# A change to a kernel

A Trainium2 kernel in raw Bass. Each change is traced through the code before it is run; then its result is given, and at the end why.

## The inputs

From the reference program:

~~~python
kernel_name = 'mk_xattn_ffn_d1_seqx_r2_62bb82'
~~~

The reference program's inputs, by name, type and shape:

~~~text
x: float32 [2, 2048, 512]
ctx_1024: float32 [2, 128, 512]
L0_xattn_Wq: float32 [512, 512]
L0_xattn_Wkv: float32 [512, 1024]
L0_ffn_w_gate: float32 [1536, 512]
L0_ffn_w_up: float32 [1536, 512]
L0_ffn_w_down: float32 [512, 1536]
~~~

## The kernel

This version passes the check below. Parts that the changes do not touch are left out, as marked.

~~~python
from contextlib import ExitStack
import concourse.bass as bass
from concourse import mybir
P = 128
B, S, D = 2, 2048, 512
KV = 128
I = 1536
T = B * S
EPS = 1e-5
QMAX = 32767.0
TINY = 1e-12
BLK = 32
NG = T // 512
TI = 4
KC = D // P
OC = I // P
UPG = OC // 2
NU = NG * UPG
GPB = NG // B
UW = 1024
NBLK = OC * D // BLK
SCALE = float(D) ** -0.5
ROUND = 12582912.0
PV_LAG = TI + 3
X2_LAG = PV_LAG + 1
H_LAG = X2_LAG + TI + 3
W_SLOT = NG * TI + 4
WTOP = 2048.0
# ... lines 29 to 33 left out
ALU = mybir.AluOpType
ACT = mybir.ActivationFunctionType
AX = mybir.AxisListType
RMAX = bass.bass_isa.ReduceOp.max
def need(eng, sem, value):
    if isinstance(value, int) and value <= 0:
        return
    eng.wait_ge(sem, value)
def build(nc, x, ctx_in, wq_in, wkv_in, wg_in, wu_in, wd_in, out):
    x_v = x.rearrange("b (p j i) d -> b j p (i d)", p=P, j=GPB, i=TI)
    out_v = out.rearrange("b (p j i) d -> b j p (i d)", p=P, j=GPB, i=TI)
    gate_d = nc.dram_tensor("gate_park", [NU, P, UW], F32).ap()
    up_d = nc.dram_tensor("up_park", [NU, P, UW], F32).ap()
    x2_d = nc.dram_tensor("x2_park", [NG, P, TI * D], F32).ap()
    wd_d = nc.dram_tensor("wdown_park", [P, 12288], F16).ap()
    with ExitStack() as stack:
        def sem(name):
            return stack.enter_context(nc.semaphore(name))
        big = stack.enter_context(nc.sbuf_tensor("big", [P, 51200], F32))
        small = stack.enter_context(nc.sbuf_tensor("small", [P, 1840], F32))
        ps = stack.enter_context(nc.psum_tensor("ps", [P, 8, 512], F32))
        def part(start, words):
            return big[:, start:start + words]
        def cut(start, words):
            return small[:, start:start + words]
        X = part(0, 16384).rearrange("p (g i d) -> p g i d", g=NG, i=TI)
        XT = part(0, 16384).bitcast(F16).rearrange("p (g l k t) -> p g l k t", g=NG, l=2, k=KC)
        OT = part(0, 12288).bitcast(F16).rearrange("p (s l c t) -> p s l c t", s=2, l=2, c=OC)
        ring6 = part(12288, 4096).rearrange("p (s w) -> p s w", s=4)
        ring5 = part(6144, 6144).rearrange("p (s w) -> p s w", s=6)
        gate_s = part(4096, 2048).rearrange("p (s w) -> p s w", s=2)
        HT0 = 16384
        HT = part(HT0, 16384).rearrange("p (g k t) -> p g k t", g=NG, k=KC)
        cmean = part(HT0 + 2048, 128)
        ctx_sb = part(HT0 + 4096, 1024).rearrange("p (b d) -> p b d", b=B)
        ctxT = part(HT0 + 5120, 1024).rearrange("p (k b s) -> p k b s", k=KC, b=B)
        KT = part(HT0 + 6144, 1024).rearrange("p (k s) -> p k s", k=KC)
        Mraw = part(HT0 + 7168, 1024).rearrange("p (k s) -> p k s", k=KC)
        wkv = part(HT0 + 8192, 4096).rearrange("p (k n) -> p k n", k=KC)
        wqT = part(HT0 + 12288, 2048).rearrange("p (k n) -> p k n", k=KC)
        wq = part(HT0 + 14336, 2048).rearrange("p (k n) -> p k n", k=KC)
        gate_out = part(HT0, 2048).rearrange("p (s w) -> p s w", s=2)
        wd_prep = part(HT0 + 2048, 6144).bitcast(F16).rearrange("p (l c n) -> p l c n", l=2, c=OC)
        WG = part(32768, 6144).bitcast(F16).rearrange("p (l k o) -> p l k o", l=2, k=KC)
        WN = part(38912, 6144)
        U0 = 45056
        WU = part(U0, 6144).bitcast(F16).rearrange("p (l k o) -> p l k o", l=2, k=KC)
        WD = part(U0, 6144).bitcast(F16).rearrange("p (l c n) -> p l c n", l=2, c=OC)
        M = part(U0, 1024).rearrange("p (k b s) -> p k b s", k=KC, b=B)
        V = part(U0 + 1024, 1024).rearrange("p (b d) -> p b d", b=B)
        xTs = part(U0 + 2048, 1024).rearrange("p (s k t) -> p s k t", s=2, k=KC)
        Pe = part(U0 + 3072, 512).rearrange("p (i s) -> p i s", i=TI)
        PTs = part(U0 + 3584, 512).rearrange("p (i t) -> p i t", i=TI)
        h2 = part(U0 + 4096, 2048).rearrange("p (s d) -> p s d", s=4)
        hq = part(U0, 2048).bitcast(I16).rearrange("p (s w) -> p s w", s=2)
        Q = part(HT0, 24576).bitcast(I16).rearrange("p (u w) -> p u w", u=NU)
        up_out = part(40960, 2048).rearrange("p (s w) -> p s w", s=2)
        AHEAD = 4
        sweep_own = part(43008, 2048).rearrange("p (s w) -> p s w", s=2)
        sweep_early = part(36864, 4096).rearrange("p (s w) -> p s w", s=4)
        sweep_late = part(0, 4096).rearrange("p (s w) -> p s w", s=4)
        def gate_in(j, late):
            return sweep_own[:, j] if j < 2 else (sweep_late if late else sweep_early)[:, j - 2]
        def spare(v, k):
            return part((None, 0, 3072, 4096)[v // 12] + 512 * k, 512)
        def sig_int(v):
            return sigq if v % 2 == 0 or v < 12 else spare(v, 0).bitcast(U16)
        def magnitude(v):
            if v < 12:
                return aq[:, v % 2]
            return aq[:, v % 3] if v % 3 < 2 else spare(v, 1).bitcast(I16)
        qa5 = part(40960, 2048).bitcast(I16).rearrange("p (s w) -> p s w", s=4)
        qb5 = part(43008, 2048).bitcast(I16).rearrange("p (s w) -> p s w", s=4)
        qa = part(40960, 1024).bitcast(I16).rearrange("p (s w) -> p s w", s=2)
        qb = part(41984, 1024).bitcast(I16).rearrange("p (s w) -> p s w", s=2)
        x2_in = part(43008, 2048).rearrange("p (s w) -> p s w", s=2)
        bn = cut(0, 192).rearrange("p (n s) -> p n s", n=32)
        ve = cut(256, 32)
        rs1 = cut(288, 32)
        nmax = cut(320, 32)
        rsum = cut(352, 32)
        rinv = cut(384, 32)
        negm = cut(416, 32)
        xsum = cut(192, 32)
        ssq = cut(224, 32)
        rs2 = cut(448, 32)
        ve1 = cut(1504, 32)
        smax = cut(480, 32)
        mv = cut(1800, 16).rearrange("p (n s) -> p n s", n=8)
        half = cut(512, 32)
        bmax = cut(544, 192)
        binv = cut(736, 192)
        bscl = cut(928, 192)
        ident = cut(1120, 128)
        squares = cut(1248, 256).bitcast(mybir.dt.bfloat16)
        aq = cut(0, 1024).bitcast(I16).rearrange("p (s w) -> p s w", s=2)
        sigq = cut(1024, 512).bitcast(U16)
        hcol = cut(1544, 32)
        gcol = cut(1544, 48)
        ucol = cut(1592, 48)
        scol = cut(1640, 2)
        ocol = cut(1688, 21)
        sc = cut(1736, 64)
        names = ("hmx hall gmx gall umx uall smx sall omx oall wmx0 wall0 wmx1 wall1 wmx2 wall2 "
                 "pw0 pw1 pw2 rpw xs xinv fg gt gsc grc ginv fu usc uinv ut urc st ssc sinv src su ot osc "
                 "oinv orc oo fin0 fin").split()
        col = {n: sc[:, k:k + 1] for k, n in enumerate(names)}
        x_ld = [sem(f"x_ld{g}") for g in range(NG)]
        ctx_ld, wq_ld, wk_ld, wv_ld = sem("ctx_ld"), sem("wq_ld"), sem("wk_ld"), sem("wv_ld")
        wg_ld = [sem("wg_ld0"), sem("wg_ld1")]
        wn_ld = {m: sem(f"wn_ld{m}") for m in (1, 2)}
        consts = sem("consts")
        pro_mm, pro_ev, pro_c = sem("pro_mm"), sem("pro_ev"), sem("pro_c")
        ve1_d, rs1_d = sem("ve1_d"), sem("rs1_d")
        xt_mm, xt_ev, sc_mm, nmax_d, exp_d = sem("xt_mm"), sem("xt_ev"), sem("sc_mm"), sem("nmax_d"), sem("exp_d")
        smax_d, rinv_d = sem("smax_d"), sem("rinv_d")
# ... lines 150 to 175 left out
        def batch(g):
            return g // GPB
        @block.sync
        def _(sp):
# ... lines 180 to 182 left out
            for g in range(NG):
                sp.dma_start(X[:, g].rearrange("p i d -> p (i d)"), x_v[g // GPB, g % GPB]).then_inc(x_ld[g], 16)
                if g == 0:
                    sp.dma_start(wkv[:, :, D:2 * D],
# ... lines 187 to 197 left out
            def park_gate(g):
                for n in range(UPG):
                    sp.wait_ge(g_ev, g * UPG + n + 1)
                    sp.dma_start(gate_d[g * UPG + n], gate_out[:, n % 2]).then_inc(g_st[n % 2], 16)
# ... lines 202 to 210 left out
            def fetch_gate(v, j, late):
                need(sp, a_mx, v - 5)
                sp.dma_start(gate_in(j, late), gate_d[v]).then_inc(g_ld[j], 16)
# ... lines 214 to 218 left out
            def park_up(n, s):
                sp.wait_ge(u_ev, n + 1)
                sp.dma_start(up_d[n], up_out[:, s]).then_inc(u_st[s], 16)
            def group_a(g, last_late):
                for n in range(UPG):
                    park_up(g * UPG + n, n % 2)
                    for k in (2 * n + AHEAD, 2 * n + AHEAD + 1):
                        fetch_gate(12 * g + k, k % 6, last_late and k >= 12)
# ... lines 227 to 265 left out
            def fetch_x2(g, r):
                sp.dma_start(x2_in[:, r], x2_d[g, :, r * UW:(r + 1) * UW]).then_inc(x2_ld[r], 16)
            def store_out(b, j, g, r):
                sp.wait_ge(fin_d, 2 * g + r + 1)
                sp.dma_start(out_v[b, j, :, r * UW:(r + 1) * UW], x2_in[:, r]).then_inc(out_st[r], 16)
            def fetch_up(n, s):
                sp.wait_ge(uq_d, n - 3)
                sp.dma_start(ring6[:, s], up_d[n]).then_inc(r6_ld[s], 16)
# ... lines 274 to 282 left out
                for r in range(2):
                    sp.wait_ge(out_st[r], 16 * (s + 1))
                    fetch_x2(s + 1, r)
            with nc.sync.Fori(1, 3) as t:
                for s in range(2):
                    g = 2 * t + s
                    for n in range(UPG):
                        fetch_up((g + 2) * UPG + n, (s * UPG + n) % 4)
                    for r in range(2):
                        store_out(batch(g), g % GPB, g, r)
                    for r in range(2):
                        sp.wait_ge(out_st[r], 16 * (g + 1))
                        fetch_x2(g + 1, r)
            for g in range(NG - 2, NG):
                for r in range(2):
                    store_out(g // GPB, g % GPB, g, r)
                if g < NG - 1:
                    for r in range(2):
                        sp.wait_ge(out_st[r], 16 * (g + 1))
                        fetch_x2(g + 1, r)
            for r in range(2):
                sp.wait_ge(out_st[r], 16 * NG)
        @block.gpsimd
        def _(pool):
            nc.gpsimd.memset(ident, 0.0).then_inc(consts, 1)
            nc.gpsimd.memset(half, -0.5).then_inc(consts, 1)
            nc.gpsimd.memset(cmean, 1.0 / D).then_inc(consts, 1)
            pool.wait_ge(consts, 1)
            nc.gpsimd.affine_select(out=ident, in_=ident, compare_op=ALU.not_equal, fill=1.0, base=0,
                                    pattern=[[-1, P]], channel_multiplier=1).then_inc(consts, 1)
            pool.wait_ge(consts, 4)
            def rstd1(g):
                r = rs1[:, TI * g:TI * g + TI]
                pool.wait_ge(ve1_d, g + 1)
                nc.gpsimd.tensor_tensor(r, ve1[:, TI * g:TI * g + TI], half[:, TI * g:TI * g + TI],
                                        ALU.pow).then_inc(rs1_d, 1)
                pool.wait_ge(rs1_d, 2 * g + 1)
                nc.gpsimd.tensor_scalar(r, r, SCALE, 1.0, ALU.mult, ALU.mult).then_inc(rs1_d, 1)
            for g in range(2):
                rstd1(g)
            def all_max(k, src, dst):
                pool.wait_ge(col_max, k + 1)
                nc.gpsimd.partition_all_reduce(col[dst], col[src], P, RMAX).then_inc(col_all, 1)
            def quant_weights(at, blocks, base):
                w = WN[:, bass.ds(at * blocks * BLK, blocks * BLK)]
                wb = w.rearrange("p (n e) -> p n e", e=BLK)
                inv = binv[:, bass.ds(at * blocks, blocks)].unsqueeze(2).to_broadcast([P, blocks, BLK])
                scl = bscl[:, bass.ds(at * blocks, blocks)].unsqueeze(2).to_broadcast([P, blocks, BLK])
                nc.gpsimd.tensor_tensor(wb, wb, inv, ALU.mult).then_inc(w_inv, 1)
                pool.wait_ge(w_inv, base + at + 1)
                nc.gpsimd.tensor_scalar(w, w, ROUND, 1.0, ALU.add, ALU.mult).then_inc(w_rnd, 1)
                pool.wait_ge(w_rnd, 2 * base + 2 * at + 1)
                nc.gpsimd.tensor_scalar(w, w, -ROUND, 1.0, ALU.add, ALU.mult).then_inc(w_rnd, 1)
                pool.wait_ge(w_rnd, 2 * base + 2 * at + 2)
                nc.gpsimd.tensor_tensor(wb, wb, scl, ALU.mult).then_inc(w_deq, 1)
            def normalise(g):
                c = bass.ds(TI * g, TI)
                pool.wait_ge(ve2_d, g + 1)
                nc.gpsimd.tensor_tensor(rs2[:, c], ve[:, c], half[:, c], ALU.pow).then_inc(rs2_d, 1)
                pool.wait_ge(rs2_d, g + 1)
                for i in range(TI):
                    need(pool, ht_mm, TI * g + i - 3)
                    nc.gpsimd.tensor_scalar(h2[:, i], X[:, g, i], negm[:, bass.ds(TI * g + i, 1)],
                                            rs2[:, bass.ds(TI * g + i, 1)], ALU.add, ALU.mult).then_inc(h2_d, 1)
            all_max(0, "wmx0", "wall0")
            pool.wait_ge(w_blk, 1)
            quant_weights(0, NBLK // 8, 0)
            rstd1(2)
# ... lines 351 to 360 left out
            all_max(2, "wmx1", "wall1")
            pool.wait_ge(w_blk, 2)
            quant_weights(0, NBLK, 8)
            all_max(3, "wmx2", "wall2")
            pool.wait_ge(w_blk, 3)
            quant_weights(0, NBLK, 9)
            all_max(4, "gmx", "gall")
            pool.wait_ge(ginv_d, 1)
            pool.wait_ge(wd_st, 16)
            for s in range(2):
                pool.wait_ge(g_st[s], 16 * NU // 2)
            def gate_int(v):
                pool.wait_ge(g_ld[v % 6], 16 * (v // 6) + 16)
                if v >= 40:
                    pool.wait_ge(a_mx, 36)
                nc.gpsimd.tensor_scalar(Q[:, v], gate_in(v % 6, v >= 36), col["ginv"], 1.0,
                                        ALU.mult, ALU.mult).then_inc(q_d, 1)
            for v in range(NU):
                gate_int(v)
            all_max(5, "smx", "sall")
            pool.wait_ge(sinv_d, 1)
            pool.wait_ge(u_mm, 3 * UPG)
            for v in range(1, NU, 2):
                need(pool, b_d, v - 3)
                nc.gpsimd.tensor_scalar(gate_s[:, v // 2 % 2], Q[:, v], col["sinv"], 1.0,
                                        ALU.mult, ALU.mult).then_inc(gs_d, 1)
                pool.wait_ge(sig_d, NU + v + 1)
                nc.gpsimd.tensor_scalar(gate_in(v % 6, True).bitcast(I32), gate_in(v % 6, True), 65536.0, 1.0,
                                        ALU.mult, ALU.mult).then_inc(si_d, 1)
            all_max(6, "umx", "uall")
            pool.wait_ge(uinv_d, 1)
            for s in range(2):
                pool.wait_ge(u_st[s], 16 * NU // 2)
            for n in range(3, NU, 4):
                pool.wait_ge(r5_ld[n % 6], 16 * (n // 6) + 16)
                need(pool, o_mx, n - 3)
                nc.gpsimd.tensor_scalar(qa5[:, 3], ring5[:, n % 6], col["uinv"], 1.0, ALU.mult, ALU.mult).then_inc(pu_d, 1)
            all_max(7, "omx", "oall")
        @block.tensor
        def _(pe):
            def turn(dst, src):
                return nc.tensor.transpose(dst, src, ident)
            pe.wait_ge(consts, 4)
            pe.wait_ge(ctx_ld, 16)
            for b in range(B):
                for k in range(KC):
                    mm = turn(ps[:, b, k * P:(k + 1) * P], ctx_sb[:, b, k * P:(k + 1) * P])
                mm.then_inc(pro_mm, 1)
            pe.wait_ge(wq_ld, 16)
            for k in range(KC):
                for m in range(KC):
                    mm = turn(ps[:, 4 + k, m * P:(m + 1) * P], wq[:, k, m * P:(m + 1) * P])
                mm.then_inc(pro_mm, 1)
            pe.wait_ge(wk_ld, 16)
            pe.wait_ge(pro_ev, 2)
            for m in range(KC):
                for k in range(KC):
                    mm = nc.tensor.matmul(ps[:, 2 + m // 2, (m % 2) * 256:(m % 2) * 256 + 256],
                                          wkv[:, k, m * P:(m + 1) * P],
                                          ctxT[:, k].rearrange("p b s -> p (b s)"), start=(k == 0), stop=(k == KC - 1))
                if m % 2:
                    mm.then_inc(pro_mm, 1)
            def value(b):
                for k in range(KC):
                    mm = nc.tensor.matmul(ps[:, 4 + b], ctxT[:, k, b], wkv[:, k, D:2 * D],
                                          start=(k == 0), stop=(k == KC - 1))
                mm.then_inc(pro_mm, 1)
            pe.wait_ge(wv_ld, 16)
            pe.wait_ge(pro_ev, 6)
            value(0)
            pe.wait_ge(pro_ev, 8)
            for h in range(KC):
                for m in range(KC):
                    mm = nc.tensor.matmul(ps[:, 6 + h // 2, (h % 2) * 256:(h % 2) * 256 + 256],
                                          wqT[:, m, h * P:(h + 1) * P], KT[:, m],
                                          start=(m == 0), stop=(m == KC - 1))
                if h % 2:
                    mm.then_inc(pro_mm, 1)
            value(1)
            pe.wait_ge(pro_ev, 11)
            for k in range(KC):
                mm = nc.tensor.matmul(ps[:, 2, 0:256], cmean, Mraw[:, k], start=(k == 0), stop=(k == KC - 1))
            mm.then_inc(pro_mm, 1)
            NT = NG * TI
            def turn_x(n):
                need(pe, xt_ev, n - 1)
                for k in range(KC):
                    mm = turn(ps[:, n % 2, k * P:(k + 1) * P], X[:, n // TI, n % TI, k * P:(k + 1) * P])
                mm.then_inc(xt_mm, 1)
            def scores(n):
                g, i = n // TI, n % TI
                if i == 0:
                    need(pe, exp_d, TI * (g - 1))
                pe.wait_ge(xt_ev, n + 1)
                for k in range(KC):
                    mm = nc.tensor.matmul(ps[:, 2 + g % 2, i * P:(i + 1) * P], xTs[:, n % 2, k], M[:, k, batch(g)],
                                          start=(k == 0), stop=(k == KC - 1))
                mm.then_inc(sc_mm, 1)
            def turn_p(g):
                need(pe, pt_ev, g)
                for i in range(TI):
                    pe.wait_ge(exp_d, TI * g + i + 1)
                    mm = turn(ps[:, 4, i * P:(i + 1) * P], Pe[:, i])
                mm.then_inc(pt_mm, 1)
            def attend(n):
                pe.wait_ge(pt_ev, n // TI + 1)
                need(pe, x2_d_s, n - 1)
                nc.tensor.matmul(ps[:, 5 + n % 2], PTs[:, n % TI], V[:, batch(n // TI)],
                                 start=True, stop=True).then_inc(av_mm, 1)
            def turn_h(n):
                need(pe, ht_ev, n)
                pe.wait_ge(h2_d, n + 1)
                for k in range(KC):
                    mm = turn(ps[:, 7, k * P:(k + 1) * P], h2[:, n % 4, k * P:(k + 1) * P])
                mm.then_inc(ht_mm, 1)
            def turn_weights(m, c, bank, gap):
                if c == 0:
                    pe.wait_ge(w_deq, 8 + m)
                if c >= gap:
                    pe.wait_ge(wt_lo, m * OC + c - gap + 1)
                for k in range(KC):
                    at = k * I + c * P if m == 2 else c * D + k * P
                    mm = turn(ps[:, bank, k * P:(k + 1) * P], WN[:, at:at + P])
                mm.then_inc(wt_mm, 1)
            pe.wait_ge(x_ld[0], 16)
            turn_x(0)
            pe.wait_ge(pro_c, 1)
            pe.wait_ge(pro_ev, 12)
            for n in range(NT + H_LAG + 1):
                if n + 1 < NT:
                    turn_x(n + 1)
                if n < NT:
                    scores(n)
                if PV_LAG <= n < NT + PV_LAG:
                    attend(n - PV_LAG)
                if W_SLOT <= n < W_SLOT + OC:
                    if n == W_SLOT:
                        pe.wait_ge(xt_ev, NT)
                        pe.wait_ge(exp_d, NT)
                    turn_weights(0, n - W_SLOT, n % 4, 4)
                if n % TI == 2 and TI <= n < NT + TI:
                    turn_p(n // TI - 1)
                if H_LAG <= n < NT + H_LAG:
                    turn_h(n - H_LAG)
            def unit(w, g, n, done):
                for j in range(2):
                    o = (2 * n + j) * P
                    for k in range(KC):
                        if done is g_mm and isinstance(g, int) and g + n + j == 0:
                            pe.wait_ge(hlo_d, k + 1)
                        for a, b in ((0, 0), (1, 0), (0, 1)):
                            mm = nc.tensor.matmul(ps[:, 2 * (n % 2) + j], w[:, a, k, o:o + P], XT[:, g, b, k],
                                                  start=(k == 0 and a + b == 0), stop=(k == KC - 1 and b == 1))
                mm.then_inc(done, 1)
            def product(w, g, mm_sem, ev_sem, turned=None):
                for n in range(UPG):
                    need(pe, ev_sem, g * UPG + n - 1)
                    unit(w, g, n, mm_sem)
                    if turned is not None:
                        for c in (2 * n, 2 * n + 1):
                            turn_weights(turned, c, 4 + c % 4, 4)
            def gate(g, turned=None):
                if not (isinstance(g, int) and g == 0):
                    pe.wait_ge(hlo_d, g + KC)
                product(WG, g, g_mm, g_ev, turned)
            pe.wait_ge(wt_lo, OC)
            gate(0)
            with nc.tensor.Fori(1, 3) as g:
                gate(g)
            gate(3, 1)
            with nc.tensor.Fori(4, 6) as g:
                gate(g)
            gate(6, 2)
# ... lines 534 to 536 left out
            product(WU, 0, u_mm, u_ev)
            with nc.tensor.Fori(1, NG) as g:
                product(WU, g, u_mm, u_ev)
            def down(g, s):
                need(pe, fin_d, 2 * g - 2)
                for n in range(UPG):
# ... lines 543 to 545 left out
                    for i in range(TI):
                        for c in (2 * n, 2 * n + 1):
                            for a, b in ((0, 0), (0, 1), (1, 0)):
                                mm = nc.tensor.matmul(ps[:, 4 * s + i], OT[:, s, a, c, i * P:(i + 1) * P], WD[:, b, c],
                                                      start=(c == 0 and a + b == 0), stop=(c == OC - 1 and a == 1))
                        if n == UPG - 1 and i % 2:
                            mm.then_inc(dn_mm, 1)
            pe.wait_ge(wd_ld[0], 16)
            pe.wait_ge(u_ev, NU)
            down(0, 0)
            down(1, 1)
            with nc.tensor.Fori(1, NG // 2) as t:
                for s in range(2):
                    down(2 * t + s, s)
        @block.scalar
        def _(act):
            def copy(dst, src):
                return nc.scalar.activation(dst, src, ACT.Copy)
            for b in range(B):
                act.wait_ge(pro_mm, b + 1)
                copy(ctxT[:, :, b], ps[:, b].rearrange("p (k s) -> p k s", k=KC)).then_inc(pro_ev, 1)
            for k in range(KC):
                act.wait_ge(pro_mm, k + 3)
                copy(wqT[:, :, k * P:(k + 1) * P], ps[:, 4 + k].rearrange("p (m s) -> p m s", m=KC)).then_inc(pro_ev, 1)
            for m in range(2):
                act.wait_ge(pro_mm, m + 7)
                copy(KT[:, 2 * m:2 * m + 2], ps[:, 2 + m].rearrange("p (k s) -> p k s", k=2)).then_inc(pro_ev, 1)
            act.wait_ge(pro_mm, 9)
            copy(V[:, 0], ps[:, 4]).then_inc(pro_ev, 1)
            for m in range(2):
                act.wait_ge(pro_mm, m + 10)
                copy(Mraw[:, 2 * m:2 * m + 2], ps[:, 6 + m].rearrange("p (k s) -> p k s", k=2)).then_inc(pro_ev, 1)
            act.wait_ge(pro_mm, 12)
            copy(V[:, 1], ps[:, 5]).then_inc(pro_ev, 1)
            NT = NG * TI
            def take_xT(n):
                act.wait_ge(xt_mm, n + 1)
                need(act, sc_mm, n - 1)
                copy(xTs[:, n % 2], ps[:, n % 2].rearrange("p (k t) -> p k t", k=KC)).then_inc(xt_ev, 1)
            def exps(n):
                g, i = n // TI, n % TI
                act.wait_ge(nmax_d, g + 1)
                need(act, pt_mm, g)
                nc.scalar.activation(Pe[:, i], ps[:, 2 + g % 2, i * P:(i + 1) * P], ACT.Exp, bias=nmax[:, n:n + 1],
                                     scale=rs1[:, n:n + 1], accum_out=rsum[:, n:n + 1]).then_inc(exp_d, 1)
            def take_pT(g):
                act.wait_ge(pt_mm, g + 1)
                need(act, av_mm, TI * g)
                copy(PTs, ps[:, 4].rearrange("p (i t) -> p i t", i=TI)).then_inc(pt_ev, 1)
            def spread(n):
                act.wait_ge(negm_d, n + 1)
                need(act, ssq_d, n)
                nc.scalar.activation(squares, X[:, n // TI, n % TI], ACT.Square, bias=negm[:, n:n + 1],
                                     accum_out=ssq[:, n:n + 1]).then_inc(ssq_d, 1)
            def take_hT(n):
                act.wait_ge(ht_mm, n + 1)
                t = (n % TI) * P
                copy(HT[:, n // TI, :, t:t + P], ps[:, 7].rearrange("p (k t) -> p k t", k=KC)).then_inc(ht_ev, 1)
            def weights_hi(m, c, bank):
                act.wait_ge(wt_mm, m * OC + c + 1)
                src = ps[:, bank]
                if m == 2:
                    dst = wd_prep[:, 0, c]
                else:
                    dst = (WG, WU)[m][:, 0, :, c * P:(c + 1) * P]
                    src = src.rearrange("p (k o) -> p k o", k=KC)
                copy(dst, src).then_inc(wt_hi, 1)
            take_xT(0)
            for n in range(NT + H_LAG + 2):
# ... lines 615 to 634 left out
            def h_int(g):
                need(act, hlo_d, g + KC - 2 if g > 1 else 0)
                nc.scalar.activation(hq[:, g % 2], HT[:, g].rearrange("p k t -> p (k t)"), ACT.Copy,
                                     scale=col["xinv"]).then_inc(hq_d, 1)
            h_int(1)
            def take_gate(g, turned=None):
                for n in range(UPG):
                    act.wait_ge(g_mm, g * UPG + n + 1)
                    need(act, g_mx, g * UPG + n - 1)
                    if not (isinstance(g, int) and g == 0 and n < 2):
                        act.wait_ge(g_st[n % 2], 16 * (g * (UPG // 2) + n // 2))
                    copy(gate_out[:, n % 2], ps[:, 2 * (n % 2):2 * (n % 2) + 2].rearrange("p b w -> p (b w)")).then_inc(g_ev, 1)
                    if isinstance(g, int) and g == 0 and n + 2 < NG:
                        h_int(n + 2)
                    if turned is not None:
                        for c in (2 * n, 2 * n + 1):
                            weights_hi(turned, c, 4 + c % 4)
# ... lines 652 to 659 left out
            def take_up(n, s, first):
                act.wait_ge(u_mm, n + 1)
                if not first:
                    act.wait_ge(u_mx, n - 1)
                    act.wait_ge(u_st[s], 8 * (n - s))
                copy(up_out[:, s], ps[:, 2 * s:2 * s + 2].rearrange("p b w -> p (b w)")).then_inc(u_ev, 1)
            def sweep_a(v):
                act.wait_ge(g_ld[v % 6], 16 * (v // 6) + 16)
                need(act, a_mx, v - 1 if v < 14 else v - 2)
                nc.scalar.activation(magnitude(v), gate_in(v % 6, v >= 36), ACT.Abs, scale=col["ginv"]).then_inc(aq_d, 1)
            def sigmoid(v):
                act.wait_ge(q_d, v + 1)
                act.wait_ge(aq_d, v + 1)
                nc.scalar.activation(gate_in(v % 6, v >= 36), Q[:, v], ACT.Sigmoid, scale=col["gsc"]).then_inc(sig_d, 1)
            def sweep_b(g, k):
                v = 12 * (g - 4) + k
                if isinstance(g, int) and g == 4 and k < 6:
                    act.wait_ge(a_mx, NU - 5 + k)
                else:
                    act.wait_ge(b_d, v - 5)
                nc.scalar.activation(gate_in(k % 6, True), Q[:, v], ACT.Sigmoid, scale=col["gsc"]).then_inc(sig_d, 1)
            def group_b(g):
                for n in range(UPG):
                    sweep_b(g, 2 * n)
                    sweep_b(g, 2 * n + 1)
                    if not (isinstance(g, int) and g == 4 and n == 0):
                        take_up(g * UPG + n, n % 2, False)
# ... lines 687 to 704 left out
            def magnitudes(t, k):
                s = k % 6
                n = 12 * t + k
                act.wait_ge(r5_ld[s], 16 * (2 * t + k // 6) + 16)
                need(act, o_mx, n - 3)
                nc.scalar.activation(qa5[:, k % 4], ring5[:, s], ACT.Abs, scale=col["uinv"]).then_inc(au_d, 1)
                nc.scalar.activation(qb5[:, k % 4], Q[:, n], ACT.Abs).then_inc(ag_d, 1)
# ... lines 712 to 718 left out
            def up_int(t, k):
                s = k % 4
                n = 12 * t + k
                act.wait_ge(r6_ld[s], 16 * (3 * t + k // 4) + 16)
                need(act, oq_d, n - 1)
                nc.scalar.activation(qa[:, k % 2], ring6[:, s], ACT.Copy, scale=col["uinv"]).then_inc(uq_d, 1)
# ... lines 725 to 731 left out
        def _(dve):
            count = [0]
            def linked(ins):
                count[0] += 1
                ins.then_inc(link, 1)
                dve.wait_ge(link, count[0])
            def scalar2(dst, src, s1, s2, op0=ALU.mult, op1=ALU.mult):
                linked(nc.vector.tensor_scalar(dst, src, s1, s2, op0, op1))
            linked(nc.vector.memset(scol, 0.0))
            linked(nc.vector.memset(ocol, 0.0))
            def block_max(at, parts, ready):
                n = NBLK // parts
                dve.wait_ge(ready, 16)
                return nc.vector.tensor_reduce(bmax[:, at * n:(at + 1) * n],
                                               WN[:, at * n * BLK:(at + 1) * n * BLK].rearrange("p (n e) -> p n e", e=BLK),
                                               AX.X, ALU.max, apply_absolute_value=True)
            def block_scales(m):
                scalar2(bscl, bmax, 1.0 / 7.0, TINY, ALU.mult, ALU.max)
                linked(nc.vector.reciprocal(binv, bscl))
                nc.vector.tensor_reduce(col[f"wmx{m}"], bscl, AX.X, ALU.max).then_inc(col_max, 1)
            def common_scale(m, k):
                dve.wait_ge(col_all, k + 1)
                linked(nc.vector.tensor_scalar(col["rpw"].bitcast(I32), col[f"wall{m}"].bitcast(I32), 0x7F800000, None,
                                               ALU.bitwise_and))
                scalar2(col[f"pw{m}"], col["rpw"], 1.0 / WTOP, 1.0)
                linked(nc.vector.reciprocal(col["rpw"], col[f"pw{m}"]))
                nc.vector.tensor_scalar(bscl, bscl, col["rpw"], None, ALU.mult).then_inc(w_blk, 1)
            NT = NG * TI
            def stats1(n):
                if n % TI == 0:
                    dve.wait_ge(x_ld[n // TI], 16)
                nc.vector.bn_stats(bn[:, n], X[:, n // TI, n % TI]).then_inc(bn1_d, 1)
            def var1(g):
                dve.wait_ge(bn1_d, TI * g + TI)
                for i in range(TI):
                    nc.vector.bn_aggr(mv[:, i], bn[:, TI * g + i]).then_inc(mv1_d, 1)
                dve.wait_ge(mv1_d, TI * g + TI)
                nc.vector.tensor_scalar(ve1[:, TI * g:TI * g + TI], mv[:, 0:TI, 1], EPS, None,
                                        ALU.add).then_inc(ve1_d, 1)
            def score_max(g):
                c = slice(TI * g, TI * g + TI)
                dve.wait_ge(sc_mm, TI * g + TI)
                nc.vector.tensor_reduce(smax[:, c], ps[:, 2 + g % 2].rearrange("p (i s) -> p i s", i=TI), AX.X,
                                        ALU.max).then_inc(smax_d, 1)
                dve.wait_ge(smax_d, g + 1)
                dve.wait_ge(rs1_d, 2 * g + 2)
                nc.vector.scalar_tensor_tensor(nmax[:, c], smax[:, c], -1.0, rs1[:, c], ALU.mult,
                                               ALU.mult).then_inc(nmax_d, 1)
            def residual(n):
                g, i = n // TI, n % TI
                if i == 0:
                    dve.wait_ge(exp_d, TI * g + TI)
                    nc.vector.reciprocal(rinv[:, n:n + TI], rsum[:, n:n + TI]).then_inc(rinv_d, 1)
                    dve.wait_ge(rinv_d, g + 1)
                dve.wait_ge(av_mm, n + 1)
                nc.vector.scalar_tensor_tensor(X[:, g, i], ps[:, 5 + n % 2], rinv[:, n:n + 1], X[:, g, i],
                                               ALU.mult, ALU.add, accum_out=xsum[:, n:n + 1]).then_inc(x2_d_s, 1)
            def mean2(n):
                dve.wait_ge(x2_d_s, n + 1)
                nc.vector.tensor_scalar(negm[:, n:n + 1], xsum[:, n:n + 1], -1.0 / D, None, ALU.mult).then_inc(negm_d, 1)
            def var2(g):
                c = slice(TI * g, TI * g + TI)
                dve.wait_ge(ssq_d, TI * g + TI)
                nc.vector.tensor_scalar(ve[:, c], ssq[:, c], 1.0 / D, EPS, ALU.mult, ALU.add).then_inc(ve2_d, 1)
            def h_max(n):
                dve.wait_ge(ht_ev, n + 1)
                t = (n % TI) * P
                nc.vector.tensor_reduce(hcol[:, n:n + 1], HT[:, n // TI, :, t:t + P], AX.XY, ALU.max,
                                        apply_absolute_value=True).then_inc(hcol_d, 1)
            def weights_lo(m, c, bank):
                dve.wait_ge(wt_hi, m * OC + c + 1)
                src = ps[:, bank]
                if m == 2:
                    hi, lo = wd_prep[:, 0, c], wd_prep[:, 1, c]
                else:
                    hi, lo = ((WG, WU)[m][:, l, :, c * P:(c + 1) * P] for l in range(2))
                    src = src.rearrange("p (k o) -> p k o", k=KC)
                nc.vector.tensor_tensor(lo, src, hi, ALU.subtract).then_inc(wt_lo, 1)
            for g in range(2):
                for i in range(TI):
                    stats1(TI * g + i)
                var1(g)
                linked(block_max(g, 2, wg_ld[g]))
            dve.wait_ge(pro_mm, 13)
            dve.wait_ge(pro_ev, 11)
            for k in range(KC):
                last = nc.vector.tensor_tensor(M[:, k].rearrange("p b s -> p (b s)"), Mraw[:, k], ps[:, 2, 0:256],
                                               ALU.subtract)
            last.then_inc(pro_c, 1)
            for n in range(NT + H_LAG + 2):
                if X2_LAG <= n < NT + X2_LAG:
                    residual(n - X2_LAG)
                if n % TI == 0 and TI <= n < NT + TI:
                    score_max(n // TI - 1)
                if n + 2 * TI < NT:
                    stats1(n + 2 * TI)
                    if n % TI == TI - 1:
                        var1(n // TI + 2)
                if X2_LAG <= n < NT + X2_LAG:
                    mean2(n - X2_LAG)
                if n % TI == 1 and X2_LAG + TI < n <= NT + X2_LAG + 1:
                    var2((n - 1 - X2_LAG) // TI - 1)
                if n == 0:
                    block_scales(0)
                if n == 1:
                    common_scale(0, 0)
                if H_LAG + 1 < n <= NT + H_LAG + 1:
                    h_max(n - H_LAG - 2)
                if W_SLOT + 1 < n <= H_LAG + NT:
                    weights_lo(0, n - W_SLOT - 2, (n - 2) % 4)
            def quant_scale(scale, inv, tmp, rec, whole, factor):
                scalar2(col[tmp], col[whole], factor, 1.0 / QMAX)
                scalar2(col[scale], col[tmp], TINY, None, ALU.max, ALU.bypass)
                linked(nc.vector.reciprocal(col[rec], col[scale]))
                return nc.vector.tensor_scalar(col[inv], col[rec], factor, None, ALU.mult)
            dve.wait_ge(hcol_d, NT)
            nc.vector.tensor_reduce(col["hmx"], hcol, AX.X, ALU.max).then_inc(col_max, 1)
            for c in range(H_LAG + NT - 1 - W_SLOT, OC):
                weights_lo(0, c, (W_SLOT + c) % 4)
# ... lines 851 to 853 left out
            for k in range(KC):
# ... lines 855 to 857 left out
                dve.wait_ge(hhi_d, k + 1)
                nc.vector.tensor_tensor(lo, src, hi, ALU.subtract).then_inc(hlo_d, 1)
            def split_h(g):
                hi, lo = (XT[:, g, l].rearrange("p k t -> p (k t)") for l in range(2))
                dve.wait_ge(hq_d, g + KC)
                nc.vector.tensor_copy(hi, hq[:, g % 2]).then_inc(hhi_d, 1)
                dve.wait_ge(hhi_d, g + KC)
                nc.vector.tensor_tensor(lo, hq[:, g % 2], hi, ALU.subtract).then_inc(hlo_d, 1)
            split_h(1)
            scalar2(col["fg"], col["xs"], col["pw0"], 1.0)
            def gate_max(g, turned=None, units=range(UPG)):
                for n in units:
                    dve.wait_ge(g_ev, g * UPG + n + 1)
                    nc.vector.tensor_reduce(gcol[:, bass.ds(g * UPG + n, 1)], gate_out[:, n % 2], AX.X, ALU.max,
                                            apply_absolute_value=True).then_inc(g_mx, 1)
                    if isinstance(g, int) and g == 0 and n + 2 < NG:
                        split_h(n + 2)
                    if turned is not None:
                        for c in (2 * n, 2 * n + 1):
                            weights_lo(turned, c, 4 + c % 4)
            gate_max(0)
            linked(block_max(0, 1, wn_ld[1]))
            block_scales(1)
            common_scale(1, 2)
# ... lines 882 to 884 left out
            gate_max(4, units=range(2))
            linked(block_max(0, 1, wn_ld[2]))
            block_scales(2)
            common_scale(2, 3)
# ... lines 889 to 892 left out
            dve.wait_ge(g_mx, NU)
            nc.vector.tensor_reduce(col["gmx"], gcol, AX.X, ALU.max).then_inc(col_max, 1)
            dve.wait_ge(col_all, 5)
            quant_scale("gsc", "ginv", "gt", "grc", "gall", col["fg"]).then_inc(ginv_d, 1)
            scalar2(col["fu"], col["xs"], col["pw1"], 1.0)
            def up_max(n, s):
                dve.wait_ge(u_ev, n + 1)
                nc.vector.tensor_reduce(ucol[:, bass.ds(n, 1)], up_out[:, s], AX.X, ALU.max,
                                        apply_absolute_value=True).then_inc(u_mx, 1)
            def round_sig(dst, src):
                nc.vector.tensor_scalar(dst, src, 65536.0, 65535.0, ALU.mult, ALU.min).then_inc(r_d, 1)
            def round_a(v):
                dve.wait_ge(sig_d, v + 1)
                need(dve, a_mx, v - 1 if v > 12 else v)
                round_sig(sig_int(v), gate_in(v % 6, v >= 36))
            def act_max(v):
                dve.wait_ge(aq_d, v + 1)
                dve.wait_ge(r_d, v + 1)
                s = v % 2
                nc.vector.tensor_tensor_reduce(gate_in(v % 6, v >= 36), magnitude(v), sig_int(v), 1.0, scol[:, s:s + 1],
                                               ALU.mult, ALU.max, scol[:, s:s + 1]).then_inc(a_mx, 1)
            def act_int(m):
                v = 2 * m
                dve.wait_ge(r_d, NU + m + 1)
                nc.vector.scalar_tensor_tensor(Q[:, v], Q[:, v], col["sinv"], sigq, ALU.mult, ALU.mult).then_inc(b_d, 1)
            def act_int_odd(m, j, s):
                v = 2 * m + 1
                dve.wait_ge(gs_d, m + 1)
                dve.wait_ge(si_d, m + 1)
                nc.vector.scalar_tensor_tensor(Q[:, v], gate_in(j, True).bitcast(I32), 65535.0, gate_s[:, s],
                                               ALU.min, ALU.mult).then_inc(b_d, 1)
            def group_b(g):
                for n in range(UPG):
                    v = 12 * (g - 4) + 2 * n
                    dve.wait_ge(sig_d, NU + v + 1)
                    need(dve, b_d, v - 1)
                    round_sig(sigq, gate_in(2 * n % 6, True))
                    if not (isinstance(g, int) and g == 4 and n == 0):
                        up_max(g * UPG + n - 1, (n - 1) % 2)
                    act_int(6 * (g - 4) + n)
                    act_int_odd(6 * (g - 4) + n, (2 * n + 1) % 6, n % 2)
# ... lines 934 to 943 left out
            dve.wait_ge(a_mx, NU)
            nc.vector.tensor_reduce(col["smx"], scol, AX.X, ALU.max).then_inc(col_max, 1)
            scalar2(col["su"], col["gsc"], 1.0 / 65536.0, 1.0)
            dve.wait_ge(col_all, 6)
# ... lines 948 to 953 left out
            dve.wait_ge(u_mx, NU)
            nc.vector.tensor_reduce(col["umx"], ucol, AX.X, ALU.max).then_inc(col_max, 1)
            dve.wait_ge(col_all, 7)
            quant_scale("usc", "uinv", "ut", "urc", "uall", col["fu"]).then_inc(uinv_d, 1)
            scalar2(col["oo"], col["ssc"], col["usc"], 1.0)
            def o_max(t, k):
                n = 12 * t + k
                if k % 4 == 3:
# ... lines 962 to 964 left out
                    dve.wait_ge(po_d, m + 1)
                    nc.vector.tensor_reduce(ocol[:, 9 + m:10 + m], ring5[:, k % 6], AX.X, ALU.max,
                                            apply_absolute_value=True).then_inc(o_mx, 1)
                    return
# ... lines 969 to 977 left out
            dve.wait_ge(o_mx, NU)
            nc.vector.tensor_reduce(col["omx"], ocol, AX.X, ALU.max).then_inc(col_max, 1)
            dve.wait_ge(col_all, 8)
            linked(quant_scale("osc", "oinv", "ot", "orc", "oall", col["oo"]))
            scalar2(col["fin"], col["osc"], col["pw2"], 1.0)
            def o_int(t, k):
# ... lines 984 to 994 left out
                dve.wait_ge(ohi_d, n + 1)
                nc.vector.tensor_tensor(lo, qb[:, k % 2], hi, ALU.subtract).then_inc(olo_d, 1)
            def finish(g, s):
                for r in range(2):
                    dve.wait_ge(dn_mm, 2 * g + r + 1)
                    dve.wait_ge(x2_ld[r], 16 * g + 16)
                    nc.vector.scalar_tensor_tensor(x2_in[:, r], ps[:, 4 * s + 2 * r:4 * s + 2 * r + 2].rearrange("p b w -> p (b w)"),
                                                   col["fin"], x2_in[:, r], ALU.mult, ALU.add).then_inc(fin_d, 1)
            for k in range(UPG):
                o_int(0, k)
# ... lines 1005 to 1015 left out
_INS = ['x', 'ctx_1024', 'L0_xattn_Wq', 'L0_xattn_Wkv', 'L0_ffn_w_gate', 'L0_ffn_w_up', 'L0_ffn_w_down']
_OUTS = [((B, S, D), 'float32')]
def kernel(**inputs):
# ... lines 1019 to 1024 left out
    for name in _INS:
        a = _np.ascontiguousarray(inputs[name])
        arrays[f"in_{name}_dram"] = a
        args.append(nc.dram_tensor(f"in_{name}_dram", a.shape, _mybir.dt.from_np(a.dtype), kind="ExternalInput").ap())
    for i, (shape, dtype) in enumerate(_OUTS):
        dt = _mybir.dt.from_np(_np.dtype(dtype))
        args.append(nc.dram_tensor(f"out_{i}_dram", shape, dt, kind="ExternalOutput").ap())
# ... lines 1032 to 1036 left out
~~~

## The check

Each version is built for the chip and then run in the instruction-level simulator with its race detector on. The run must end, and the outputs must be finite and agree with the reference within bounds. A version can fail by a data race, a semaphore race, a deadlock, NaN or inf, wrong values, a read of memory that it has not written, or a refusal by the build. The simulator fills memory that was never written with NaN and refuses most reads of bytes that still belong to an earlier tile. The race detector takes semaphore waits and drains, with what follows from them, as order. Queue order serves between TensorE's matmuls and transposes, except in the row-tile case below; on another engine it does not order a compute instruction's write after an earlier compute instruction's read, whatever the distance. It also counts as data races, when nothing orders them, two engines on one PSUM bank and 32-partition quadrant, reads included; two matmuls from different row tiles of one tiling mode into one bank and quadrant; and two Pool instructions in which different Q7 cores both read or both write the same 16 partitions, the cores being counted from each operand's start partition. A wait on an engine's compute instruction covers its earlier compute instructions. Most reads of SBUF or PSUM bytes last written under another tensor's name are refused, padding included.

## Change 1, to the kernel above

~~~diff
--- before.py
+++ after.py
@@ -64,11 +64,9 @@
         gate_s = part(4096, 2048).rearrange("p (s w) -> p s w", s=2)
         HT0 = 16384
         HT = part(HT0, 16384).rearrange("p (g k t) -> p g k t", g=NG, k=KC)
-        cmean = part(HT0 + 2048, 128)
         ctx_sb = part(HT0 + 4096, 1024).rearrange("p (b d) -> p b d", b=B)
         ctxT = part(HT0 + 5120, 1024).rearrange("p (k b s) -> p k b s", k=KC, b=B)
         KT = part(HT0 + 6144, 1024).rearrange("p (k s) -> p k s", k=KC)
-        Mraw = part(HT0 + 7168, 1024).rearrange("p (k s) -> p k s", k=KC)
         wkv = part(HT0 + 8192, 4096).rearrange("p (k n) -> p k n", k=KC)
         wqT = part(HT0 + 12288, 2048).rearrange("p (k n) -> p k n", k=KC)
         wq = part(HT0 + 14336, 2048).rearrange("p (k n) -> p k n", k=KC)
@@ -120,6 +118,7 @@
         ve1 = cut(1504, 32)
         smax = cut(480, 32)
         mv = cut(1800, 16).rearrange("p (n s) -> p n s", n=8)
+        wmean = cut(1816, 4)
         half = cut(512, 32)
         bmax = cut(544, 192)
         binv = cut(736, 192)
@@ -306,11 +305,10 @@
         def _(pool):
             nc.gpsimd.memset(ident, 0.0).then_inc(consts, 1)
             nc.gpsimd.memset(half, -0.5).then_inc(consts, 1)
-            nc.gpsimd.memset(cmean, 1.0 / D).then_inc(consts, 1)
             pool.wait_ge(consts, 1)
             nc.gpsimd.affine_select(out=ident, in_=ident, compare_op=ALU.not_equal, fill=1.0, base=0,
                                     pattern=[[-1, P]], channel_multiplier=1).then_inc(consts, 1)
-            pool.wait_ge(consts, 4)
+            pool.wait_ge(consts, 3)
             def rstd1(g):
                 r = rs1[:, TI * g:TI * g + TI]
                 pool.wait_ge(ve1_d, g + 1)
@@ -400,7 +398,7 @@
         def _(pe):
             def turn(dst, src):
                 return nc.tensor.transpose(dst, src, ident)
-            pe.wait_ge(consts, 4)
+            pe.wait_ge(consts, 3)
             pe.wait_ge(ctx_ld, 16)
             for b in range(B):
                 for k in range(KC):
@@ -429,6 +427,7 @@
             pe.wait_ge(pro_ev, 6)
             value(0)
             pe.wait_ge(pro_ev, 8)
+            pe.wait_ge(pro_c, 1)
             for h in range(KC):
                 for m in range(KC):
                     mm = nc.tensor.matmul(ps[:, 6 + h // 2, (h % 2) * 256:(h % 2) * 256 + 256],
@@ -437,10 +436,6 @@
                 if h % 2:
                     mm.then_inc(pro_mm, 1)
             value(1)
-            pe.wait_ge(pro_ev, 11)
-            for k in range(KC):
-                mm = nc.tensor.matmul(ps[:, 2, 0:256], cmean, Mraw[:, k], start=(k == 0), stop=(k == KC - 1))
-            mm.then_inc(pro_mm, 1)
             NT = NG * TI
             def turn_x(n):
                 need(pe, xt_ev, n - 1)
@@ -484,7 +479,6 @@
                 mm.then_inc(wt_mm, 1)
             pe.wait_ge(x_ld[0], 16)
             turn_x(0)
-            pe.wait_ge(pro_c, 1)
             pe.wait_ge(pro_ev, 12)
             for n in range(NT + H_LAG + 1):
                 if n + 1 < NT:
@@ -574,7 +568,8 @@
             copy(V[:, 0], ps[:, 4]).then_inc(pro_ev, 1)
             for m in range(2):
                 act.wait_ge(pro_mm, m + 10)
-                copy(Mraw[:, 2 * m:2 * m + 2], ps[:, 6 + m].rearrange("p (k s) -> p k s", k=2)).then_inc(pro_ev, 1)
+                copy(M[:, 2 * m:2 * m + 2].rearrange("p k b s -> p k (b s)"),
+                     ps[:, 6 + m].rearrange("p (k s) -> p k s", k=2)).then_inc(pro_ev, 1)
             act.wait_ge(pro_mm, 12)
             copy(V[:, 1], ps[:, 5]).then_inc(pro_ev, 1)
             NT = NG * TI
@@ -807,17 +802,17 @@
                     hi, lo = ((WG, WU)[m][:, l, :, c * P:(c + 1) * P] for l in range(2))
                     src = src.rearrange("p (k o) -> p k o", k=KC)
                 nc.vector.tensor_tensor(lo, src, hi, ALU.subtract).then_inc(wt_lo, 1)
+            dve.wait_ge(pro_ev, 6)
+            linked(nc.vector.tensor_reduce(wmean, wqT, AX.X, ALU.add))
+            scalar2(wmean, wmean, -1.0 / D, 1.0)
+            for m in range(KC):
+                last = nc.vector.tensor_scalar(wqT[:, m], wqT[:, m], wmean[:, m:m + 1], None, ALU.add)
+            last.then_inc(pro_c, 1)
             for g in range(2):
                 for i in range(TI):
                     stats1(TI * g + i)
                 var1(g)
                 linked(block_max(g, 2, wg_ld[g]))
-            dve.wait_ge(pro_mm, 13)
-            dve.wait_ge(pro_ev, 11)
-            for k in range(KC):
-                last = nc.vector.tensor_tensor(M[:, k].rearrange("p b s -> p (b s)"), Mraw[:, k], ps[:, 2, 0:256],
-                                               ALU.subtract)
-            last.then_inc(pro_c, 1)
             for n in range(NT + H_LAG + 2):
                 if X2_LAG <= n < NT + X2_LAG:
                     residual(n - X2_LAG)
~~~

### Trace

1. Hunks in order.
   - `cmean` and `Mraw`, two views in the HT0 area, go.
   - `wmean = cut(1816, 4)` is added.
   - Pool loses the `cmean` memset; its `consts` wait becomes 3, and so does PE's.
   - PE gains `pe.wait_ge(pro_c, 1)` before the wq·K product (banks 6 and 7). It loses `pe.wait_ge(pro_ev, 11)`, the mean matmul into bank 2 with its `pro_mm` increment, and the later `pro_c` wait.
   - ACT writes `M` straight from banks 6 and 7.
   - DVE now waits for `pro_ev` 6, reduces `wqT` into `wmean`, scales it, and adds it to `wqT` in place in four instructions, the last incrementing `pro_c`. The old subtraction and its waits (`pro_mm` 13, `pro_ev` 11) go.

2. `consts` count. The increments are memset ident, memset half and affine_select, three in all. Pool waits for 1 before affine_select, and the ident memset, issued first, supplies it. Pool then waits for 3 and PE waits for 3. Both waits equal the full total, so ident and half are finished when either passes.

3. Algebra. Is the mean taken over the right axis? `turn(ps[:, 4 + k, m*P...], wq[:, k, m*P...])` puts Q dim d (chunk m) on partitions and input dim h (chunk k) on columns. ACT stores that to `wqT[:, m, k*P:(k+1)*P]`. So `wqT` is [d, m, h], and a reduction over X of [128, 4, 512] gives the sum over all 512 h for each (d, m), shape [128, 4]. `scalar2(wmean, wmean, -1.0 / D, 1.0)` gives minus the mean. The addition yields Wq[h,d] − mean_h Wq[h,d]. The old form was Mraw[h,s] − mean_h Mraw[h,s], with Mraw[h,s] = Σ_d Wq[h,d]K[s,d]. The mean is linear and K does not depend on h, so the two are equal up to fp32 rounding. Centring the weight before the product rather than after changes only the rounding order.

4. Same-engine hazards on DVE. `linked` increments `link` on the reduce and waits for it, so `wmean` is complete before `scalar2` reads it, and the reduce has finished reading `wqT` before any in-place write. `scalar2` is linked too, so the four tensor_scalars read a settled `wmean[:, m:m+1]`. The Trainium skill's Vector engine page warns that a [P,1] statistic used by the next op without a semaphore is read stale; here the wait stands between them. The four instructions touch disjoint 512-word slices for m = 0..3, and each overlaps its own input exactly rather than partially, so the two-port shift hazard does not arise.

5. Who writes `wqT` before the reduce? `pro_ev` order on ACT is 1,2 ctxT; 3..6 wqT; 7,8 KT; 9 V0; 10,11 M; 12 V1. `dve.wait_ge(pro_ev, 6)` therefore covers all four column blocks. ACT does not write `wqT` again in the prologue.

6. PE reads `wqT[:, m, h*P...]` after `pe.wait_ge(pro_c, 1)`. The increment sits on m = 3, and a wait on an engine's compute instruction covers its earlier compute instructions, so m = 0..2 are included. KT is covered by `pro_ev` 8. No other printed consumer uses the uncentred `wqT`; KT and V come from `wkv` and `ctxT`.

7. Could there be a cycle? DVE waits for `pro_ev` 6, which needs `pro_mm` 6, which needs `consts` 3, `ctx_ld` and `wq_ld`. PE reaches `pro_c` after value(0), needing `pro_ev` 8, which ACT gives from `pro_mm` 8. DVE has only two memsets before this block. Pool's `rstd1(0)` waits for `ve1_d`, now later because stats follow the centring, but PE's prologue needs nothing from it. The sync lines 180-182 and 187-197 are left out; what they wait on is not judged.

8. `pro_mm` count: ctx 2, wq 6, K 8, value(0) 9, product 10 and 11, value(1) 12. ACT waits for `m + 10` = 10, 11 and then 12. The old 13 was waited for only by the deleted DVE line among the printed ones.

9. New `M` writes. `M[:, 2*m:2*m+2]` is [128, 2, 2, 128]; merging b and s, contiguous in the 1024-word part, gives [128, 2, 256]. The source bank splits 512 as (2, 256), so shapes match. ACT reads PSUM and writes fp32 SBUF legally. `scores(0)` reads `M[:, k, batch(g)]` after the kept `pe.wait_ge(pro_ev, 12)`, which covers 10 and 11. WN ends at 38912 + 6144 = 45056 = U0, so the weight blocks in WN do not touch M; V starts 1024 words on.

10. Does losing the `pro_ev` 11 wait expose a bank? `turn_x(0)` writes bank 0, last read by ACT at `pro_ev` 1, while PE has passed 8. value(1) writes bank 5, last read at `pro_ev` 4. The products write banks 6 and 7, read at 5 and 6. Inside the loop, `turn_x(1)` uses bank 1 (read at 2), scores bank 2 (KT, read at 7), and attend banks 5 and 6 (read at 12 and 10), all after `pro_ev` 12. DVE no longer touches bank 2 in the prologue, and `score_max` waits for `sc_mm`.

11. Later reuse of `wqT` bytes: HT group 6 starts at HT0 + 12288 and is written by `take_hT` after `ht_mm`. PE issued those transposes after passing `pro_c` and after the product, so DVE's accesses and PE's reads are both behind it. `hq` overwriting M comes after scores, through the PE chain; M's writer is now ACT itself, and its writes already precede PE's reads.

12. `wmean` occupies words 1816..1819. `mv` ends at 1816, `sc` at 1800, and the tensor has 1840. The reduce writes all four words before they are read. The `aq` and `sigq` views end at 1536. All operands are fp32 in SBUF from partition 0, and the tensor_scalar form with a pointer scalar and None is already used on `bscl`.

13. Do the removed DVE waits carry other order? `residual` waits for `av_mm` and `exp_d`, `h_max` for `ht_ev`, `weights_lo` for `wt_hi`. Each names its own producer.

14. The riskiest access is the in-place rewrite of `wqT` between ACT's copies and PE's product. It is closed by `dve.wait_ge(pro_ev, 6)` in front and `pe.wait_ge(pro_c, 1)` behind, with `linked` between reduce and add. No fault was found, so a pass is forecast, with residual doubt from the omitted lines.

Verdict before the run: it passes the check (chance of passing: 93 in 100).

### Result

The version failed with a data race.

~~~text
RaceCondition: Single-core race (core 0)
READ(big) without proper synchronization with prior op WRITE(big) that updates x_ld1 to 16, but this READ only waited on x_ld1 >= 0. The prior op is SDMA packets on HWDGE queue of SP (qSPDynamicHW) engines 0,1,2,3,4,5,6,7,8,9,10,11,12,13,14,15 (#6 on engine 0).
Prior Instruction I-58 :  SP DMACopy out=[dt.float32@big_set+2048:[[51200, 128], [1, 2048]]] in=[dt.float32@in_x_dram_set+2048:[[8192, 128], [1, 2048]]] queue=qSPDynamicHW mode=Copy oob_is_err=True cce_op=AluOpType.bypass single_packet=False ant_dge_precooked=True  update:S[x_ld1]+=16
Current Instruction I-1411 :  PE Matmult wait:S[xt_ev]>=3 out=[dt.float32@ps_set:[[4096, 128], [1, 128]]] in=[dt.float32@small_set+1120:[[1840, 128], [1, 128]], dt.float32@big_set+2048:[[51200, 128], [1, 128]]] start_tensor_calc=True stop_tensor_calc=True is_transpose=True tile_size=(128, 128) tile_position=(0, 0) 
~~~

## Trying a fix

The message names a PE transpose that waits for xt_ev >= 3 and reads big from word 2048, the start of X group 1, against the DMA that updates x_ld1. That is turn_x(4), whose own wait is xt_ev >= n - 1 = 3. PE's only printed direct X load wait is x_ld[0]. In the old order pro_c came after DVE's stats1(4), which waits for x_ld[1], so PE's later pro_c wait carried that load. The change moves pro_c before both statistics groups, and the order is lost. A repair must put x_ld[1] before turn_x(4). For group g >= 2, turn_p(g - 2), one slot earlier, waits for exp_d, hence nmax_d and DVE's stats of group g, so those reads stay ordered. A direct wait at n == TI leaves the weight centring intact; moving pro_c back behind the stats would restore an accidental dependency.

~~~diff
--- before.py
+++ after.py
@@ -439,4 +439,6 @@
             NT = NG * TI
             def turn_x(n):
+                if n == TI:
+                    pe.wait_ge(x_ld[1], 16)
                 need(pe, xt_ev, n - 1)
                 for k in range(KC):
~~~

PE queue order places the new wait before all four transposes of turn_x(4) and every later read of group 1. The count 16 is the full increment of that single load, and DVE already waits for it. No storage or semaphore total changes. A cycle is unlikely, since DVE needs the same load before score_max(0). The remaining risk is another order formerly carried by pro_c, or one resting on a left-out line. Chance of passing: 89 in 100.

The patched version passed the check.

The run confirms that the wait for `x_ld[1]` closes the reported race and that no second fault stood behind it; the patched version was not run on a chip. The patch cures the fault: `turn_x(4)` now has its own order after the load, the centring stays whole, and no overlap between printed steps is given up. The same wait beside `pe.wait_ge(x_ld[0], 16)` would also serve, but would hold back group 0.

## Why change 1 failed

The rule that decides the case is in the Trainium skill's DMA page: only the full completion count shows that a DMA's data has landed. PE can wait for that count, or for an increment that follows such a wait on another engine, directly or through a chain of further waits.

Before the change, `pe.wait_ge(pro_c, 1)` ahead of the main loop gave this order at second hand. With `pro_c` incremented ahead of the statistics, nothing gives it for `turn_x(4)`, so a chip could transpose stale bytes if the load were late (not run).

The trace in hindsight. Step 13 fell short. What it says of the waits it lists holds, but it asked "Do the removed DVE waits carry other order?" and looked only at DVE consumers. Step 1 had listed PE's lost wait before the main loop, yet no step asked what the old `pro_c` increment had proved to PE. Step 7 even noted that "stats follow the centring" and drew only a delay for Pool from it.

Step 10 took `turn_x(0)` and `turn_x(1)` for their PSUM banks and never traced who loads `X` for them. Following `turn_x` up to the first tile of the next group, with the question which printed wait covers its load, would have shown the gap.

Steps 6 and 11 treated `pro_c` only as the guard of `wqT`. Their claims about those bytes hold, as do the counts in steps 2, 5 and 8, but they do not cover `X`. Step 14 then named the rewrite of `wqT` as the riskiest access and forecast a pass. The rewrite is guarded as it says; the exposed access was PE's read of `X`, visible in the printed lines.

To carry over. When a semaphore increment moves earlier in an engine's program, list every wait and instruction it used to follow, and for each engine waiting on it check which reads and writes relied on that inherited order and have no other. For buffers loaded by DMA, go up to the first read of each later group.
